# A change to a kernel

A Trainium2 kernel in raw Bass. Each change is traced through the code before it is run; then its result is given, and at the end why.

## The inputs

The reference program's inputs, by name, type and shape:

~~~text
L0_attn_x: float32 [2, 512, 256]
L0_attn_w_qkv: float32 [768, 256]
L0_attn_w_out: float32 [256, 256]
L0_ffn_Wg: float32 [16, 256]
L0_ffn_W1: float32 [16, 176, 256]
L0_ffn_W3: float32 [16, 176, 256]
L0_ffn_W2: float32 [16, 256, 176]
L0_ffn_Ws1: float32 [352, 256]
L0_ffn_Ws3: float32 [352, 256]
L0_ffn_Ws2: float32 [256, 352]
L0_c: float32 [2, 256]
L0_wmod: float32 [256, 1536]
L1_attn_Wq: float32 [256, 256]
L1_attn_bq: float32 [256]
L1_attn_Wk: float32 [16, 256]
L1_attn_bk: float32 [16]
L1_attn_Wv: float32 [16, 256]
L1_attn_bv: float32 [16]
L1_attn_Wo: float32 [256, 256]
L1_attn_bo: float32 [256]
L1_ffn_w12: float32 [8, 256, 256]
L1_ffn_w3: float32 [8, 256, 128]
L1_ffn_router_w: float32 [8, 256]
L1_ffn_expert_bias: float32 [8]
L1_ffn_sw1: float32 [1024, 256]
L1_ffn_sw2: float32 [1024, 256]
L1_ffn_sw3: float32 [256, 1024]
L1_c: float32 [2, 256]
L1_wmod: float32 [256, 1536]
~~~

## The kernel

This version passes the check below. Parts that the changes do not touch are left out, as marked.

~~~python
from contextlib import ExitStack
import numpy as np
import concourse.bass as bass
from concourse import mybir
F32 = mybir.dt.float32
F32R = mybir.dt.float32r
I32 = mybir.dt.int32
ACT = mybir.ActivationFunctionType
ALU = mybir.AluOpType
X = mybir.AxisListType.X
P = 128
B, S, D = 2, 512, 256
KC = D // P
NT = S // P
# ... lines 15 to 36 left out
EXPERTS = [16, 8]
# ... lines 38 to 46 left out
EARLY = 2
EU = 2 * EARLY
CONSTS = 27
RSQRT_MAGIC = float(0x5F3759DF)
def build(nc, io, out):
    ctx = ExitStack()
    with ctx:
# ... lines 54 to 57 left out
        PS = ctx.enter_context(nc.psum_tensor("PS", [P, 8, 512], F32))
        qk0_scr = nc.dram_tensor("qk0_scr", [UNITS, ROWS, 2, S], F32, kind="Internal").ap()
        q1_scr = nc.dram_tensor("q1_scr", [UNITS, ROWS, S], F32, kind="Internal").ap()
        k1_scr = nc.dram_tensor("k1_scr", [B, 2, DH, S], F32, kind="Internal").ap()
        mx_scr = [nc.dram_tensor(f"mx{l}_scr", [UNITS, 2, S], F32, kind="Internal").ap() for l in range(2)]
        x = sb("x", [P, B, NT, D])
        ident = sb("ident", [P, P])
        identR = sb("identR", [P, P], F32R)
        maskR = sb("maskR", [P, 5 * KEYS0 + 3 * P], F32R)
        mask0 = [maskR[:, 0:2 * KEYS0], maskR[:, KEYS0:3 * KEYS0]]
        mask0T = maskR[:, 3 * KEYS0:5 * KEYS0]
        mask1 = maskR[:, 5 * KEYS0:5 * KEYS0 + 2 * P]
        mask1T = maskR[:, 5 * KEYS0 + 2 * P:]
        headmask = sb("headmask", [P, H])
        zeroR = sb("zeroR", [P, P], F32R)
        tri = sb("tri", [P, 16, 16])
        esel = sb("esel", [P, P + 1])
        ct = sb("ct", [P, 2, KC, B])
        sc = sb("sc", [P, 2, KC, B])
        wmod = [sb(f"wmod{l}", [P, KC, 6 * D]) for l in range(2)]
# ... lines 78 to 85 stand in the diff
        wout = [[sb(f"wout{l}_{n}", [P, OC, D], F32R) for n in ("hi", "lo")] for l in range(2)]
        wq1 = [sb(f"wq1_{n}", [P, KC, D], F32R) for n in ("hi", "lo")]
        wkv1 = sb("wkv1", [P, KC, P + DH])
        wg = [sb(f"wg{l}", [P, KC, EXPERTS[l]]) for l in range(2)]
        bq = sb("bq", [P, KC])
        bqs = sb("bqs", [P, KC])
        bk = sb("bk", [P, 1])
        bv = sb("bv", [P, DH])
        bo = sb("bo", [P, D])
        ebias = sb("ebias", [P, EXPERTS[1]])
        stats = sb("stats", [P, B, NT, 6])
        mv = sb("mv", [P, B, NT, 2])
        ve = sb("ve", [P, B, NT])
        rs = sb("rs", [P, B, NT])
        nt_ = sb("nt", [P, B, NT])
# ... lines 101 to 106 stand in the diff
        qF = w_raw[:, :, :].rearrange("p k n -> p (k n)").rearrange("p (m t) -> p m t", t=S)
        qk = [sb(f"qk_slot{s}", [P, 2 * S + WIN], F32R) for s in range(SLOTS)]
        k1 = sb("k1", [P, B, S], F32R)
        qm = [sb(f"q_masked{s}", [P, S], F32R) for s in range(SLOTS)]
        V = sb("V", [P, NT, UNITS, DH])
        Vs = [sb(f"V_slot{s}", [P, NT, VW]) for s in range(SLOTS)]
        V1 = sb("V1", [P, NT, B, VW])
        nmx = sb("nmx", [P, UNITS * NT])
        mxT = [sb(f"mxT_{n}", [H * NT, B, P], F32R) for n in ("hi", "lo")]
        pr = [sb(f"pr{s}", [P, SPAN1]) for s in range(2)]
        scb = [w.rearrange("p (n q) -> p n q", q=P) for w in (pr[0][:, 0:KC * B * P], hF[:, 0, 0, :])]
        o_parts = sb("o_parts", [P, 3, S])
        oF, oR, oN = (o_parts[:, i, :] for i in range(3))
        oT = [[w[:, :, :, :].rearrange("p k b t -> p (k b t)").rearrange("p (c t) -> p c t", t=S) for w in hR],
              [w[:, :, :] for w in qkR]]
        mask_raw = pr[1][:, 0:3 * KEYS0 + 3 * P]
        xnb = [xn[:, :, :], o_parts[:, 0:2, :].rearrange("p a t -> p (a t)").rearrange("p (t d) -> p t d", d=D)]
        ytmp = xn
# ... lines 125 to 127 left out
        masked = sb("masked", [P, B * NT, 16])
# ... lines 129 to 136 left out
        gact = [pr[b][:, 0:S] for b in range(B)]
        gu = [pr[b][:, S:2 * S] for b in range(B)]
        hid = [xn[:, 2 * b:2 * b + 2, :].rearrange("p t d -> p (t d)") for b in range(B)]
        hidR = [[qkR[a][:, b, :] for a in range(2)] for b in range(B)]
        in_names = ["ct", "wmod0a", "wmod0b", "wmod1", "x0", "x1", "wqkv", "ident", "mask", "csel", "tri", "esel", "headmask", "wout0", "wq1",
                    "wkv1", "wout1", "wg0", "wg1", "bq", "bk", "bv", "bo", "ebias"]
        loaded = {n: sem(f"ld_{n}") for n in in_names}
# ... lines 144 to 152 left out
        mod_ps = sem("mod_ps")
        modT_taken = sem("modT_taken")
        gate_taken = sem("gate_taken")
        shifts1_taken = sem("shifts1_taken")
# ... lines 157 to 173 left out
        o_first = sem("o_first")
        y_ps = sem("y_ps")
        x_new = sem("x_new")
        lg_ps = sem("lg_ps")
        z_ready = sem("z_ready")
        ez_ready = sem("ez_ready")
        cp_ready = sem("cp_ready")
        cT_ps = sem("cT_ps")
        cT_ready = sem("cT_ready")
        cB_ps = sem("cB_ps")
        cB_ready = sem("cB_ready")
        out_written = sem("out_written")
        at = []
        for l in range(2):
            at.append({n: sem(f"at{l}_{n}") for n in (
                "qk0", "qk1", "qk2", "qk3", "qm", "s", "mxd", "mt", "mhi", "mlo", "mw0", "mw1", "st", "p", "vs", "o", "oe", "den",
                "rd", "od", "oh", "ol")})
        ff = []
# ... lines 192 to 198 stand in the diff
        block = ctx.enter_context(nc.Block())
        @block.sync
        def _(sp):
            def load(name, dst, src):
                sp.dma_start(dst, src).then_inc(loaded[name], 16)
            load("ct", ct[:, :, :, :], io["ct"])
            for b in range(B):
                load(f"x{b}", x[:, b, :, :], io["x"][b * S:(b + 1) * S, :].rearrange("(t p) d -> p t d", p=P))
            w0 = io["wmod0"].rearrange("(k p) n -> p k n", p=P)
            load("wmod0a", wmod[0][:, :, 0:2 * D], w0[:, :, 0:2 * D])
            load("ident", ident[:, :], io["ident"])
            load("wqkv", w_raw[:, :, :], io["wqkv"].rearrange("k p n -> p k n"))
            load("wmod0b", wmod[0][:, :, 2 * D:], w0[:, :, 2 * D:])
            load("mask", mask_raw, io["mask"])
            load("csel", csel_raw, io["csel"])
            load("wmod1", wmod[1][:, :, :], io["wmod1"].rearrange("(k p) n -> p k n", p=P))
            load("tri", tri[:, :, :], io["tri"])
            load("headmask", headmask[:, :], io["headmask"])
# ... lines 217 to 249 left out
            def load_keys_major(l, g, s):
                if not (isinstance(g, int) and g == 0):
# ... lines 252 to 271 left out
            def load_ffn(l, p, s, i):
                if not (isinstance(p, int) and p == 0):
                    sp.wait_ge(ff[l]["split"], 2 * p + s - 1)
                sp.dma_start(fw[s][:, :], io[f"ffn{l}"][bass.ds(i, 1), :, :].rearrange("a p n -> (a p) n"))\
                    .then_inc(ff[l][f"w{s}"], 16)
# ... lines 277 to 308 left out
        def _(pool):
# ... lines 310 to 317 left out
            pool.wait_ge(loaded["ident"], 16)
            nc.gpsimd.tensor_copy(identR[:, :], ident[:, :]).then_inc(consts, 1)
            pool.wait_ge(loaded["mask"], 16)
# ... lines 321 to 323 left out
            pool.wait_ge(loaded["csel"], 16)
# ... lines 325 to 332 left out
            for name, pair, raw in (("wout0", wout[0], w_flat[:, 0:OC, :]), ("wq1", wq1, w_flat[:, 0:KC, :]),
                                    ("wout1", wout[1], w_flat[:, 0:OC, :])):
                pool.wait_ge(loaded[name], 16)
# ... lines 336 to 338 left out
            def ge(s, value):
                if not (isinstance(value, int) and value <= 0):
                    pool.wait_ge(s, value)
# ... lines 342 to 359 left out
                        out_low(l, b, g - 2)
                if l == 0:
                    pool.wait_ge(v_taken, 2 * B)
                    quad(0, None)
                    quad(1, None)
                for b, (start, end) in enumerate(((2, BQ + 2), (BQ + 2, QUADS))):
                    with pool.Fori(start, end) as g:
                        quad(g, b)
                out_low(l, B - 1, QUADS - 2)
                out_low(l, B - 1, QUADS - 1)
            def weights_low(l, i, s):
                f = ff[l]
                if isinstance(i, int) and i < 2:
                    pool.wait_ge(f[f"w{s}"], 16)
                    pool.wait_ge(f["hi_w"], i + 1)
                else:
                    pool.wait_ge(f["hi_w"], i + 1)
                nc.gpsimd.tensor_tensor(fwR[s][1], fw[s][:, :], fwR[s][0].bitcast(F32), ALU.subtract)\
# ... lines 378 to 385 stand in the diff
            for l in range(2):
                attention(l)
                for i in range(EARLY):
                    weights_low(l, i, i)
                for u in range(EU):
                    early_unit(l, u, u % 2)
                    if u >= EU - 2:
                        weights_low(l, u, u % 2)
                with pool.Fori(EARLY, TILES[l] // 2) as p:
                    for s in range(2):
                        weights_low(l, 2 * p + s, s)
                if TILES[l] % 2:
                    weights_low(l, TILES[l] - 1, 0)
        @block.tensor
        def _(pe):
            def ge(s, value):
                if not (isinstance(value, int) and value <= 0):
                    pe.wait_ge(s, value)
# ... lines 404 to 407 left out
                    for a, b in PASSES:
                        ins = nc.tensor.matmul(dst, left(a, c), right(b, c), start=n == 0, stop=n == total - 1)
                        n += 1
                return ins
            def shifts(l, j, bank):
                col = (0, 1, 3, 4)[j // 2] * D + (j % 2) * P
                for k in range(KC):
                    ins = nc.tensor.matmul(PS[:, bank, (l * 8 + j) * B:(l * 8 + j + 1) * B], wmod[l][:, k, col:col + P],
                                           sc[:, l, k, :], start=k == 0, stop=k == KC - 1)
                return ins
            pe.wait_ge(sc_done, 1)
            pe.wait_ge(loaded["wmod0a"], 16)
            for j in range(4):
                ins = shifts(0, j, 7)
            ins.then_inc(mod_ps, 1)
            def shifts_rest0():
                pe.wait_ge(loaded["wmod0b"], 16)
                pe.wait_ge(q0F_ready, 4)
# ... lines 426 to 436 stand in the diff
                    pe.wait_ge(v_taken, 2 * B)
                else:
                    pe.wait_ge(loaded["wmod1"], 16)
                for g in range(2):
                    for b in range(B):
                        col = (2, 5)[g] * D
                        for k in range(KC):
                            ins = nc.tensor.matmul(PS[:, GATE_BANK[l] + g, b * D:(b + 1) * D],
                                                   scb[l][:, k * B + b, :],
                                                   wmod[l][:, k, col:col + D], start=k == 0, stop=k == KC - 1)
                ins.then_inc(mod_ps, 1)
            def norm_transposes(n):
                for b in range(B):
# ... lines 450 to 457 stand in the diff
                                                      xnb[b][:, t, c * P:(c + 1) * P], ident[:, :])
                    ins.then_inc(xt_ready, 1)
            norm_transposes(0)
            BANK0 = ((0, 1, 2, 3, 4, 5), (5, 6, 7, 5, 6, 7))
            def project0(b, m):
                if m == 0:
                    pe.wait_ge(hl_ready, 2 * b + 2)
                    pe.wait_ge(wqkv_ready, 1)
                if b and m == 0:
                    pe.wait_ge(v_taken, 2)
                if b and m >= 3:
                    pe.wait_ge(q0F_ready, m - 2)
                bank = BANK0[b][m]
                if m < 4:
                    product(PS[:, bank, :], lambda a, c: wqkv[a][:, c, m * P:(m + 1) * P],
                            lambda a, c: hR[a][:, c, b, :], KC).then_inc(proj, 1)
                    return
# ... lines 475 to 480 left out
            def project1(b, m):
                if m == 0:
                    pe.wait_ge(hl_ready, 2 * (4 + b) + 2)
                    if b == 0:
                        pe.wait_ge(x_new, 4)
                        pe.wait_ge(loaded["wkv1"], 16)
# ... lines 487 to 493 left out
                elif m == 2:
                    for c in range(KC):
                        ins = nc.tensor.matmul(PS[:, bank, :], wkv1[:, c, 0:P], hF[:, c, b, :],
                                               start=c == 0, stop=c == KC - 1)
                else:
                    for t in range(NT):
                        for c in range(KC):
                            ins = nc.tensor.matmul(PS[:, bank, t * DH:(t + 1) * DH], hF[:, c, b, t * P:(t + 1) * P],
# ... lines 502 to 538 left out
            def maxima_pass(l, beside):
# ... lines 540 to 544 left out
                for b in range(B):
                    pe.wait_ge(qhi, (0, 4 * B)[l] + (4, 3)[l] * (b + 1))
                    for s in range(SLOTS):
                        scores(l, BQ * b, s, b)
                        for work in beside[b][s]:
# ... lines 550 to 584 left out
            def values(l, g, s, b):
# ... lines 586 to 609 left out
            def values_pass(l):
                def second(g, b):
                    for s in range(SLOTS):
                        if s < SLOTS - 2:
                            keys_major(l, g, s + 2, b)
                        elif isinstance(g, int) and g == BQ - 1:
                            keys_major(l, g + 1, s + 2 - SLOTS, 1)
                        elif not (isinstance(g, int) and g == QUADS - 1):
                            keys_major(l, g + 1, s + 2 - SLOTS, b)
                        if s == 0 and not (isinstance(g, int) and g == 0):
                            denominators(l, g - 1)
                        values(l, g, s, b)
# ... lines 622 to 650 left out
            def logits(l):
                E = EXPERTS[l]
                pe.wait_ge(loaded[f"wg{l}"], 16)
                for b in range(B):
                    pe.wait_ge(h_ready[b], 2 * (2 * l + 1) + 2)
                    for t in range(NT):
                        for c in range(KC):
                            ins = nc.tensor.matmul(PS[:, LOGIT_BANK, (b * NT + t) * E:(b * NT + t + 1) * E],
                                                   hF[:, c, b, t * P:(t + 1) * P], wg[l][:, c, :],
                                                   start=c == 0, stop=c == KC - 1)
                ins.then_inc(lg_ps, 1)
            def combine_rows(l):
                pe.wait_ge(cp_ready, l + 1)
                for b in range(B):
                    for t in range(NT):
                        ins = nc.tensor.transpose(PS[0:SELK, 6 + b, t * P:(t + 1) * P], cparts[:, b, t, :], ident[:, :])
                    ins.then_inc(cT_ps, 1)
            def combine_table(l, h):
                for b in range(B):
                    if h == 0:
                        pe.wait_ge(cT_ready, 2 * l + 2)
                    else:
                        pe.wait_ge(cB_ready, b + 1)
                    nc.tensor.matmul(PS[:, 6 + b, :], cselR[:, h, :], cT[:, b, :], start=True, stop=True)\
                        .then_inc(cB_ps, 1)
            def zero(*banks):
                for bank in banks:
                    nc.tensor.matmul(PS[:, bank, :], zeroR[:, :], maskR[:, 0:S], start=True, stop=True)
# ... lines 679 to 687 stand in the diff
                        ge(f["early_lo"], u + 1)
                    else:
                        ge(f["lo"], u + 1 - EU)
                    for t in range(NT):
                        for i, (a, w) in enumerate(PASSES):
                            ins = nc.tensor.matmul(PS[:, 2 * b + t // 2, (t % 2) * D:(t % 2 + 1) * D],
                                                   hidR[b][a][:, t * P:(t + 1) * P], fwR[s][w][:, 2 * D:],
                                                   start=False, stop=True, skip_group_check=True)
                    ins.then_inc(f["w2"], 1)
                def up(p, s, b):
                    u = 4 * p + 2 * s + b
                    if b == 0:
                        ge(f["split"], 2 * p + s + 1)
                    for i, name in enumerate("gu"):
                        if i == 0:
                            ge(f["silu"], u)
# ... lines 704 to 710 stand in the diff
                                lambda a, c: hR[a][:, c, b, :], KC).then_inc(f[name], 1)
                def pair(p):
                    for s in range(2):
                        up(p, s, 0)
                        if s == 1:
                            down(p, 0, 1)
                        else:
                            down(p - 1, 1, 1)
                        up(p, s, 1)
                        down(p, s, 0)
                up(0, 0, 0)
                up(0, 0, 1)
                up(0, 1, 0)
                down(0, 0, 0)
                up(0, 1, 1)
                down(0, 0, 1)
                down(0, 1, 0)
                up(1, 0, 0)
# ... lines 729 to 731 left out
                combine_table(l, 0)
                down(1, 0, 0)
                if HALVES[l] > 1:
                    combine_table(l, 1)
                up(1, 1, 0)
                down(1, 0, 1)
                up(1, 1, 1)
                down(1, 1, 0)
                with pe.Fori(2, TILES[l] // 2) as p:
                    pair(p)
                p = TILES[l] // 2
                if TILES[l] % 2:
                    up(p, 0, 0)
                    down(p - 1, 1, 1)
                    up(p, 0, 1)
                    down(p, 0, 0)
                    down(p, 0, 1)
                else:
# ... lines 750 to 762 stand in the diff
            maxima_pass(1, ([[lambda m=m: project1(1, m)] for m in range(4)], [[]] * SLOTS))
            pe.wait_ge(k1_loaded, 16 * 2 * B)
            values_pass(1)
            out_projection(1)
            zero(0, 1, 2, 3)
            norm_transposes(3)
            logits(1)
            ffn(1)
        @block.scalar
        def _(act):
            def ge(s, value):
                if not (isinstance(value, int) and value <= 0):
                    act.wait_ge(s, value)
            act.wait_ge(loaded["ct"], 16)
            nc.scalar.activation(sc[:, :, :, :], ct[:, :, :, :], ACT.Silu).then_inc(sc_done, 1)
            def gates(l):
                act.wait_ge(mod_ps, l + 3)
                bank = GATE_BANK[l]
                for g in range(2):
                    nc.scalar.activation(gate[:, l, g, :, :].rearrange("p b d -> p (b d)"), PS[:, bank + g, :],
                                         ACT.Copy, scale=2.0).then_inc(gate_taken, 1)
            def norm(n):
# ... lines 785 to 790 left out
                for b in range(B):
                    if b:
                        act.wait_ge(xt_ready, 2 * n + 2)
                        act.wait_ge(modT_taken, (1, 2, 4, 4)[n])
                        for c in range(KC):
                            nc.scalar.activation(hF[:, c, 1, :], PS[:, 6 + c, :], ACT.Identity,
                                                 bias=modT[:, l, j + c, 1:2], scale=modT[:, l, j + 2 + c, 1:2])\
                                .then_inc(h_ready[1], 1)
                    for c in range(KC):
                        act.wait_ge(h_ready[b], 2 * n + c + 1)
                        nc.scalar.activation(hR[0][:, c, b, :], hF[:, c, b, :], ACT.Copy).then_inc(hi_ready, 1)
            act.wait_ge(loaded["wqkv"], 16)
            nc.scalar.activation(wqkv[0][:, :, :], w_raw[:, :, :], ACT.Copy).then_inc(wqkv_high, 1)
            norm(0)
            def mask_q(l, b, g, s):
# ... lines 806 to 809 left out
                nc.scalar.activation(qm[s][:, :], qkR[0][:, bass.ds(head // 2, 1), :].rearrange("p m t -> p (m t)").bitcast(F32),
                                     ACT.Copy, scale=headmask[:, bass.ds(4 * head + s, 1)]).then_inc(a["qm"], 1)
            def mask_first(l, b):
                act.wait_ge(qhi, (0, 4 * B)[l] + (4, 3)[l] * b + 2)
                act.wait_ge(loaded["headmask"], 16)
# ... lines 815 to 820 left out
            def max_high(l, b):
                a = at[l]
                act.wait_ge(a["mt"], b + 1)
                nc.scalar.activation(mxT[0][:, b, :], PS[0:H * NT, MAX_BANK[l], 0:P], ACT.Copy).then_inc(a["mhi"], 1)
# ... lines 825 to 828 left out
            def take_v(b):
                for i in range(2):
                    act.wait_ge(proj, 6 * b + 4 + i + 1)
                    for j in range(2):
                        ins = nc.scalar.activation(
                            V[:, 2 * i + j, b * H:(b + 1) * H, 0:DH],
                            PS[:, 4 + 2 * b + i, j * D:(j + 1) * D].rearrange("p (h d) -> p h d", d=DH), ACT.Copy)
                    ins.then_inc(v_taken, 1)
            for m in range(4):
                act.wait_ge(proj, m + 1)
                nc.scalar.activation(qkR[0][:, m, :], PS[:, m, :], ACT.Copy, scale=SCALE if m < 2 else 1.0).then_inc(qhi, 1)
            mask_first(0, 0)
            take_v(0)
            for m in range(4):
                act.wait_ge(proj, 6 + m + 1)
                nc.scalar.activation(q0F[:, m, :], PS[:, (5, 6, 7, 5)[m], :], ACT.Copy, scale=SCALE if m < 2 else 1.0)\
# ... lines 845 to 848 left out
            for m in range(4):
                act.wait_ge(scr0_written[m], 16 * 4)
                act.wait_ge(q0F_ready, m + 1)
                nc.scalar.activation(qkR[0][:, m, :], q0F[:, m, :], ACT.Copy).then_inc(qhi, 1)
# ... lines 853 to 873 left out
            def out_high(l, b, g):
                ge(at[l]["od"], g + 1)
                nc.scalar.activation(oT[b][0][:, bass.ds(g - BQ * b, 1), :].rearrange("p c t -> p (c t)"), oN[:, :],
                                     ACT.Copy).then_inc(at[l]["oh"], 1)
# ... lines 878 to 891 left out
            def take_rows(l):
                for b in range(B):
                    act.wait_ge(cT_ps, 2 * l + b + 1)
                    nc.scalar.activation(cT[:, b, :], PS[0:SELK, 6 + b, :], ACT.Copy).then_inc(cT_ready, 1)
            def take_table(l):
                for i in range(HALVES[l] * B):
                    act.wait_ge(cB_ps, l * HALVES[0] * B + i + 1)
                    nc.scalar.activation(cB[i % B][i // B], PS[:, 6 + i % B, :], ACT.Copy).then_inc(cB_ready, 1)
            def weights_high(l, p, s):
                f = ff[l]
                i = 2 * p + s
                ge(f[f"w{s}"], 16 * (p + 1))
                if isinstance(i, int) and i < 2:
                    if l:
                        act.wait_ge(ff[0]["w2"], 2 * TILES[0])
                else:
                    ge(f["w2"], 2 * (i - 1))
                nc.scalar.activation(fwR[s][0], fw[s][:, :], ACT.Copy).then_inc(f["hi_w"], 1)
            def ffn(l):
                f = ff[l]
                def silu(u, b):
                    ge(f["g"], u + 1)
                    nc.scalar.activation(gact[b], PS[:, 4, :], ACT.Silu).then_inc(f["silu"], 1)
                def high(u, b):
                    ge(f["w2"], u - 1)
                    nc.scalar.activation(hidR[b][0], hid[b], ACT.Copy).then_inc(f["hi"], 1)
# ... lines 918 to 925 stand in the diff
                    if isinstance(u, int) and u < EU + B:
                        ge(f["early_hid"], u - 1)
                    else:
                        ge(f["gu"], u - 1 - EU)
                    silu(u, b)
                    if routed:
                        ge(f["hid"], u + 1 - 2 * SHT[l])
                    else:
                        ge(f["gu"], u + 1 - EU)
                    high(u, b)
                def pair(p, one, following, kind=None, beside=(None, None)):
                    for s in range(2):
                        for b in range(B):
                            u = 4 * p + 2 * s + b
                            if one is unit:
                                unit(u, b, routed(l, p if kind is None else kind, s))
                            else:
                                one(u, b)
                            if s == 0 and beside[b]:
                                beside[b](l)
                            if b == 0 and (one is unit or s == 1) and (s == 0 or following):
                                weights_high(l, p + s, 1 - s)
                pair(0, early_unit, True)
                pairs = TILES[l] // 2
                pair(1, unit, True, beside=(take_rows, take_table))
                for start, end in SPANS[l]:
                    with act.Fori(start, end - (end == pairs)) as p:
                        pair(p, unit, True, start)
                pair(pairs - 1, unit, TILES[l] % 2)
                if TILES[l] % 2:
                    for b in range(B):
                        unit(4 * pairs + b, b, True)
            for i in range(2):
# ... lines 959 to 970 stand in the diff
            nc.scalar.activation(bqs[:, :], bq[:, :], ACT.Copy, scale=SCALE).then_inc(act_order, 1)
            act.wait_ge(act_order, 1)
            def take_q1(b):
                for m in range(3):
                    act.wait_ge(proj, 6 * B + 4 * b + m + 1)
                    bank = ((0, 1, 2), (7, 6, 7))[b][m]
                    bias, scale = (bqs[:, m:m + 1], SCALE) if m < 2 else (bk[:, :], 1.0)
                    nc.scalar.activation(qF[:, m, :], PS[:, bank, :], ACT.Identity, bias=bias, scale=scale).then_inc(qF_ready, 1)
            def q1_high(b):
                for m in range(3):
                    act.wait_ge(qF_ready, 3 * b + m + 1)
                    nc.scalar.activation(qkR[0][:, m, :], qF[:, m, :], ACT.Copy).then_inc(qhi, 1)
            take_q1(0)
            q1_high(0)
            mask_first(1, 0)
            act.wait_ge(qlo, 4 * B + 3)
            take_q1(1)
# ... lines 988 to 1005 left out
        def _(dve):
# ... lines 1007 to 1011 left out
            def ge(s, value):
                if not (isinstance(value, int) and value <= 0):
                    dve.wait_ge(s, value)
            tt, ts, stt = nc.vector.tensor_tensor, nc.vector.tensor_scalar, nc.vector.scalar_tensor_tensor
# ... lines 1016 to 1024 left out
            def norm(n):
                l, j = n // 2, 4 * (n % 2)
                dve.wait_ge(stats_done, B * (n + 1))
                for b in range(B):
                    for t in range(NT):
                        ins = nc.vector.bn_aggr(mv[:, b, t, :], stats[:, b, t, :])
                then(ins)
                v, r, w = ve[:, :, :], rs[:, :, :], nt_[:, :, :]
                then(ts(v, mv[:, :, :, 1], EPS, None, ALU.add))
                then(ts(r.bitcast(I32), v.bitcast(I32), 1, None, ALU.logical_shift_right))
                then(ts(r.bitcast(I32), r.bitcast(I32), -1.0, RSQRT_MAGIC, ALU.mult, ALU.add))
                for _ in range(3):
                    then(tt(w, r, r, ALU.mult))
                    then(stt(w, w, -0.5, v, ALU.mult, ALU.mult))
                    then(stt(r, w, 1.5, r, ALU.add, ALU.mult))
                stt(nm[:, :, :], mv[:, :, :, 0], -1.0, r, ALU.mult, ALU.mult).then_inc(rs_ready, 1)
                for t in range(NT):
                    ins = ts(xnb[0][:, t, :], x[:, 0, t, :], mv[:, 0, t, 0:1], rs[:, 0, t:t + 1], ALU.subtract, ALU.mult)
                ins.then_inc(xn_ready[0], 1)
                if n == 0:
# ... lines 1045 to 1050 stand in the diff
                       ALU.mult, ALU.add).then_inc(h_ready[0], 1)
                for b in range(B):
                    for c in range(KC):
                        dve.wait_ge(hi_ready, 2 * (2 * n + b) + c + 1)
                        tt(hR[1][:, c, b, :], hF[:, c, b, :], hR[0][:, c, b, :].bitcast(F32), ALU.subtract)\
                            .then_inc(hl_ready, 1)
            flatT = modT[:, :, :, :].rearrange("p l j b -> p (l j b)")
            def first_modulation():
                dve.wait_ge(mod_ps, 1)
                then(nc.vector.tensor_copy(flatT[:, 0:4 * B], PS[:, 7, 0:4 * B]))
                scales = modT[:, 0, 2:4, :]
                ts(scales, scales, 1.0, None, ALU.add).then_inc(modT_taken, 1)
                dve.wait_ge(modT_taken, 1)
            def modulation_rest0():
                dve.wait_ge(mod_ps, 2)
                then(nc.vector.tensor_copy(flatT[:, 4 * B:8 * B], PS[:, 5, 4 * B:8 * B]))
                scales = modT[:, 0, 6:8, :]
                ts(scales, scales, 1.0, None, ALU.add).then_inc(modT_taken, 1)
                dve.wait_ge(modT_taken, 2)
            def modulation1():
                dve.wait_ge(shifts1_taken, 1)
                for j in (2, 6):
                    scales = modT[:, 1, j:j + 2, :]
                    ts(scales, scales, 1.0, None, ALU.add).then_inc(modT_taken, 1)
                dve.wait_ge(modT_taken, 4)
            def gate_steps(l):
                g = gate[:, l, :, :, :].rearrange("p g b d -> p (g b d)")
                dve.wait_ge(gate_taken, 2 * (l + 1))
                ts(gsign, g, 0.0, 0.5, ALU.is_ge, ALU.subtract)
                then(stt(gabs, g, -1.0, g, ALU.mult, ALU.max))
                then(stt(g, gabs, 0.5, gsign, ALU.max, ALU.mult))
            for b in range(B):
                dve.wait_ge(loaded[f"x{b}"], 16)
# ... lines 1084 to 1101 left out
            def max_low(l, b):
                a = at[l]
                dve.wait_ge(a["mhi"], b + 1)
                tt(mxT[1][:, b, :], PS[0:H * NT, MAX_BANK[l], 0:P], mxT[0][:, b, :].bitcast(F32), ALU.subtract)\
# ... lines 1106 to 1111 left out
            def divide(l, g):
# ... lines 1113 to 1117 left out
                tt(oN[:, :], oF[:, :], oR[:, :], ALU.mult).then_inc(a["od"], 1)
# ... lines 1119 to 1134 left out
            for m in range(4):
                dve.wait_ge(qhi, m + 1)
                stt(qkR[1][:, m, :], PS[:, m, :], SCALE if m < 2 else 1.0, qkR[0][:, m, :].bitcast(F32),
                    ALU.mult, ALU.subtract).then_inc(qlo, 1)
            maxima_first(0, 0)
            maxima_rest(0, 0)
            for m in range(4):
                dve.wait_ge(qhi, 4 + m + 1)
                tt(qkR[1][:, m, :], q0F[:, m, :], qkR[0][:, m, :].bitcast(F32), ALU.subtract).then_inc(qlo, 1)
# ... lines 1144 to 1148 left out
            gate_steps(0)
            spread_silu(1)
            outputs_pass(0)
            def gated(b, l, which, banks, done, count):
                for i in range(2):
                    dve.wait_ge(done, count(i))
                    y = PS[:, banks + i, :].rearrange("p (t d) -> p t d", d=D)
                    tmp = ytmp[:, 2 * i:2 * i + 2, :]
                    if l == 1 and which == 0:
                        dve.wait_ge(loaded["bo"], 16)
                        then(tt(tmp, y, bo[:, :].unsqueeze(1).to_broadcast([P, 2, D]), ALU.add))
                        y = tmp
                    then(tt(tmp, y, gate[:, l, which, b, :].unsqueeze(1).to_broadcast([P, 2, D]), ALU.mult))
                    ins = tt(x[:, b, 2 * i:2 * i + 2, :], x[:, b, 2 * i:2 * i + 2, :], tmp, ALU.add)
                ins.then_inc(x_new, 1)
                if (l, which) != (1, 1):
                    dve.wait_ge(x_new, B * (2 * l + which) + b + 1)
                    statistics(b)
# ... lines 1167 to 1181 stand in the diff
            def combine_parts(c, E):
                rows = cparts[:, :, :, :].rearrange("p b t k -> p (b t) k")
                then(nc.vector.tensor_copy(cR[:, :, 0:E], c))
                hi = cR[:, :, 0:E].bitcast(F32)
                nc.vector.tensor_copy(rows[:, :, 0:E], hi)
                tt(rows[:, :, 16:16 + E], c, hi, ALU.subtract).then_inc(cp_ready, 1)
            def router0():
                E, G, T = EXPERTS[0], 4, B * NT
                dve.wait_ge(loaded["tri"], 16)
                dve.wait_ge(lg_ps, 1)
                raw = PS[:, LOGIT_BANK, 0:T * E].rearrange("p (t e) -> p t e", e=E)
                then(nc.vector.tensor_reduce(r4[0][:, :], raw, X, ALU.max))
                tt(lg[:, :, :], raw, r4[0][:, :].unsqueeze(2).to_broadcast([P, T, E]), ALU.subtract).then_inc(z_ready, 1)
                dve.wait_ge(ez_ready, 1)
                then(nc.vector.tensor_reduce(r4[1][:, :], ez[:, :, :], X, ALU.add))
                then(nc.vector.reciprocal(r4[1][:, :], r4[1][:, :]))
                then(tt(prob[:, :, :], ez[:, :, :], r4[1][:, :].unsqueeze(2).to_broadcast([P, T, E]), ALU.mult))
                p4 = prob[:, :, :].rearrange("p t (g e) -> p t g e", e=E // G)
                then(nc.vector.tensor_reduce(gs[:, :, :], p4, X, ALU.max))
                chosen = ranks(gs[:, :, :], 2, G, tri)
                spread = chosen.unsqueeze(3).to_broadcast([P, T, G, E // G])
                m4 = masked[:, :, :].rearrange("p t (g e) -> p t g e", e=E // G)
# ... lines 1204 to 1210 stand in the diff
                E, T = EXPERTS[1], B * NT
                dve.wait_ge(loaded["ebias"], 16)
                dve.wait_ge(ez_ready, 2)
                s = ez[:, :, 0:E]
                then(tt(masked[:, :, 0:E], s, ebias[:, :].unsqueeze(1).to_broadcast([P, T, E]), ALU.add))
                chosen = ranks(masked[:, :, 0:E], 2, E, tri)
                then(tt(prob[:, :, 0:E], s, chosen, ALU.mult))
                then(nc.vector.tensor_reduce(r4[0][:, :], prob[:, :, 0:E], X, ALU.add))
# ... lines 1219 to 1228 stand in the diff
                    if half is not None:
                        ge(f["gu"], u + 1 - EU)
                        tt(hid[b], gu[b], cB[b][half], ALU.mult).then_inc(f["hid"], 1)
                    ge(f["hi"], u + 1)
                    tt(hidR[b][1], hid[b], hidR[b][0].bitcast(F32), ALU.subtract).then_inc(f["lo"], 1)
                def pair(p, kind):
                    for s in range(2):
                        half = (s + SHT[l]) % HALVES[l] if routed(l, kind, s) else None
                        for b in range(B):
                            if half is not None and isinstance(p, int) and b == 0:
                                dve.wait_ge(cB_ready, sum(HALVES[:l + 1]) * B)
                            unit(4 * p + 2 * s + b, b, half)
                pair(1, 1)
                dve.wait_ge(cB_ready, sum(HALVES[:l + 1]) * B)
                for start, end in SPANS[l]:
                    with dve.Fori(start, end) as p:
                        pair(p, start)
                if TILES[l] % 2:
                    for b in range(B):
                        unit(4 * (TILES[l] // 2) + b, b, (TILES[l] - 1 - SHT[l]) % HALVES[l])
                for b in range(B):
                    gated(b, l, 1, 2 * b, f["w2"], lambda i: 2 * TILES[l] - 1 + b)
# ... lines 1251 to 1260 stand in the diff
            def q1_low(b):
                for m in range(3):
                    dve.wait_ge(qhi, 4 * B + 3 * b + m + 1)
                    tt(qkR[1][:, m, :], qF[:, m, :], qkR[0][:, m, :].bitcast(F32), ALU.subtract).then_inc(qlo, 1)
            def take_v1(b):
                dve.wait_ge(proj, 6 * B + 4 * b + 4)
                tt(V1[:, :, b, 0:DH], PS[:, (3, 6)[b], 0:NT * DH].rearrange("p (t d) -> p t d", d=DH),
                   bv[:, :].unsqueeze(1).to_broadcast([P, NT, DH]), ALU.add).then_inc(v1_taken, 1)
            q1_low(0)
            take_v1(0)
            maxima_first(1, 0)
            take_v1(1)
            maxima_rest(1, 0)
            q1_low(1)
            maxima_first(1, 1)
            max_low(1, 0)
            maxima_rest(1, 1)
            max_low(1, 1)
# ... lines 1279 to 1283 left out
def shape_tables():
# ... lines 1285 to 1293 left out
    tri = np.broadcast_to(np.tril(np.ones((16, 16)), -1), (P, 16, 16)).astype(np.float32)
# ... lines 1295 to 1299 left out
    return {"ident": np.eye(P, dtype=np.float32), "mask": mask, "tri": np.ascontiguousarray(tri), "esel": esel,
# ... lines 1301 to 1314 left out
def kernel(**inputs):
# ... lines 1316 to 1319 left out
    arrays = {
# ... lines 1321 to 1323 left out
        "wmod0": i["L0_wmod"], "wmod1": i["L1_wmod"],
# ... lines 1325 to 1344 left out
~~~

## The check

Each version is built for the chip and then run in the instruction-level simulator with its race detector on. The run must end, and the outputs must be finite and agree with the reference within bounds. A version can fail by a data race, a semaphore race, a deadlock, NaN or inf, wrong values, a read of memory that it has not written, or a refusal by the build. The simulator fills memory that was never written with NaN and refuses most reads of bytes that still belong to an earlier tile.

## Change 1, to the kernel above

~~~diff
--- before.py
+++ after.py
@@ -78,8 +78,6 @@
         modT = sb("modT", [P, 2, 8, B])
         gate = sb("gate", [P, 2, 2, B, D])
         gsign, gabs = (wmod[0][:, :, :].rearrange("p k n -> p (k n)")[:, i * 2 * B * D:(i + 1) * 2 * B * D] for i in range(2))
-        cmpA, cmpB = (wmod[l][:, :, :].rearrange("p k n -> p (k n)")[:, 0:B * NT * 16 * 16]
-                      .rearrange("p (t a b) -> p t a b", a=16, b=16) for l in range(2))
         w_raw = sb("w_raw", [P, KC, 3 * D])
         w_flat = w_raw[:, :, :].rearrange("p k n -> p (k n)").rearrange("p (c n) -> p c n", n=D)
         wqkv = [sb(f"wqkv_{n}", [P, KC, 3 * D], F32R) for n in ("hi", "lo")]
@@ -101,6 +99,9 @@
         nm = sb("nm", [P, B, NT])
         xn = sb("xn", [P, NT, D])
         hF = sb("hF", [P, KC, B, S])
+        cmpA, cmpB = (w.rearrange("p (t a b) -> p t a b", a=16, b=16)
+                      for w in (wmod[0][:, :, :].rearrange("p k n -> p (k n)")[:, 0:B * NT * 16 * 16],
+                                hF[:, :, :, :].rearrange("p k b t -> p (k b t)")))
         hR = [sb(f"h_{n}", [P, KC, B, S], F32R) for n in ("hi", "lo")]
         qkR = [sb(f"qk_{n}", [P, 4, S], F32R) for n in ("hi", "lo")]
         q0F = hF[:, :, :, :].rearrange("p k b t -> p (k b) t")
@@ -192,7 +193,7 @@
         for l in range(2):
             ff.append({n: sem(f"ff{l}_{n}") for n in (
                 "w0", "w1", "hi_w", "split", "g", "u", "silu", "gu", "hid", "hi", "lo", "w2",
-                "early_u", "early_hid", "early_lo")})
+                "early_hid", "early_lo")})
         SPANS = [[(2, TILES[0] // 2)], [(2, SHT[1] // 2), (SHT[1] // 2, TILES[1] // 2)]]
         def routed(l, p, s):
             return 2 * p + s >= SHT[l]
@@ -378,8 +379,6 @@
                     .then_inc(f["split"], 1)
             def early_unit(l, u, b):
                 f = ff[l]
-                pool.wait_ge(f["early_u"], u + 1)
-                nc.gpsimd.tensor_tensor(hid[b], gact[b], gu[b], ALU.mult).then_inc(f["early_hid"], 1)
                 pool.wait_ge(f["hi"], u + 1)
                 nc.gpsimd.tensor_tensor(hidR[b][1], hid[b], hidR[b][0].bitcast(F32), ALU.subtract)\
                     .then_inc(f["early_lo"], 1)
@@ -426,11 +425,10 @@
                 for j in range(4, 8):
                     ins = shifts(0, j, 5)
                 ins.then_inc(mod_ps, 1)
-            def shifts1(js):
-                pe.wait_ge(loaded["wmod1"], 16)
-                for j in js:
-                    ins = shifts(1, j, 0)
-                return ins
+            def shifts1():
+                for j in range(8):
+                    ins = shifts(1, j, 7)
+                ins.then_inc(mod_ps, 1)
             def gates(l):
                 pe.wait_ge(scb_done, l + 1)
                 if l == 0:
@@ -450,8 +448,8 @@
                     pe.wait_ge(xn_ready[b], n + 1)
                     if n == 0:
                         pe.wait_ge(loaded["ident"], 16)
-                        if b == 1:
-                            pe.wait_ge(modT_taken, 1)
+                    if b == 1 and n in (0, 2):
+                        pe.wait_ge((modT_taken, shifts1_taken)[n // 2], 1)
                     for c in range(KC):
                         for t in range(NT):
                             ins = nc.tensor.transpose(PS[:, 4 + 2 * b + c, t * P:(t + 1) * P],
@@ -679,9 +677,6 @@
             def ffn(l):
                 f = ff[l]
                 pe.wait_ge(hl_ready, 2 * (2 * (2 * l + 1) + 1) + 2)
-                if l == 0:
-                    pe.wait_ge(shifts1_taken, 1)
-                    zero(0)
                 def down(p, s, b):
                     u = 4 * p + 2 * s + b
                     if isinstance(u, int) and u < EU:
@@ -704,7 +699,7 @@
                         elif isinstance(u, int) and u == 0:
                             pe.wait_ge((z_ready, ez_ready)[l], l + 1)
                         elif isinstance(u, int) and u <= EU:
-                            ge(f["early_u"], u)
+                            ge(f["early_hid"], u)
                         else:
                             ge(f["gu"], u - EU)
                         product(PS[:, 4 + i, :], lambda a, c: fwR[s][a][:, i * D + c * P:i * D + (c + 1) * P],
@@ -750,13 +745,13 @@
                     down(p - 1, 1, 1)
             out_projection(0)
             gates(1)
-            shifts1(range(4))
+            zero(0, 3)
             norm_transposes(1)
-            shifts1(range(4, 8)).then_inc(mod_ps, 1)
             pe.wait_ge(gate_taken, 4)
-            zero(1, 2, 3)
+            zero(1, 2)
             logits(0)
             ffn(0)
+            shifts1()
             norm_transposes(2)
             for m in range(4):
                 project1(0, m)
@@ -918,8 +913,6 @@
                 def early_unit(u, b):
                     ge(f["early_hid"], u - 1)
                     silu(u, b)
-                    ge(f["u"], u + 1)
-                    nc.scalar.activation(gu[b], PS[:, 5, :], ACT.Copy).then_inc(f["early_u"], 1)
                     ge(f["early_hid"], u + 1)
                     high(u, b)
                 def unit(u, b, routed):
@@ -959,12 +952,12 @@
                 weights_high(0, 0, i)
             gates(1)
             norm(1)
-            act.wait_ge(mod_ps, 5)
-            nc.scalar.activation(modT[:, 1, :, :].rearrange("p j b -> p (j b)"), PS[:, 0, 8 * B:2 * 8 * B], ACT.Copy)\
-                .then_inc(shifts1_taken, 1)
             act.wait_ge(z_ready, 1)
             nc.scalar.activation(ez[:, :, :], lg[:, :, :], ACT.Exp).then_inc(ez_ready, 1)
             ffn(0)
+            act.wait_ge(mod_ps, 5)
+            nc.scalar.activation(modT[:, 1, :, :].rearrange("p j b -> p (j b)"), PS[:, 7, 8 * B:2 * 8 * B], ACT.Copy)\
+                .then_inc(shifts1_taken, 1)
             norm(2)
             act.wait_ge(loaded["bq"], 16)
             act.wait_ge(loaded["bk"], 16)
@@ -1045,6 +1038,8 @@
                     dve.wait_ge(wqkv_high, 1)
                     tt(wqkv[1][:, :, :], w_raw[:, :, :], wqkv[0][:, :, :].bitcast(F32), ALU.subtract).then_inc(wqkv_ready, 1)
                     first_modulation()
+                if n == 2:
+                    modulation1()
                 dve.wait_ge(xt_ready, 2 * n + 1)
                 for c in range(KC):
                     ts(hF[:, c, 0, :], PS[:, 4 + c, :], modT[:, l, j + 2 + c, 0:1], modT[:, l, j + c, 0:1],
@@ -1167,15 +1162,25 @@
             def add_attention(l):
                 for b in range(B):
                     gated(b, l, 0, 4 + 2 * b, y_ps, lambda i: 4 * l + 2 * b + i + 1)
-            def ranks(values, k, m, tril):
+            def early_product(l, u):
+                f = ff[l]
+                ge(f["early_lo"], u - 1)
+                dve.wait_ge(f["silu"], u + 1)
+                dve.wait_ge(f["u"], u + 1)
+                tt(hid[u % 2], gact[u % 2], PS[:, 5, :], ALU.mult).then_inc(f["early_hid"], 1)
+            def ranks(values, k, m, tril, beside=lambda i: None):
                 A, Bv = cmpA[:, :, 0:m, 0:m], cmpB[:, :, 0:m, 0:m]
                 shape = [P, B * NT, m, m]
                 own = values.unsqueeze(3).to_broadcast(shape)
                 other = values.unsqueeze(2).to_broadcast(shape)
                 tt(A, other, own, ALU.is_gt)
+                beside(0)
                 then(tt(Bv, other, own, ALU.is_equal))
+                beside(1)
                 then(tt(Bv, Bv, tril[:, 0:m, 0:m].unsqueeze(1).to_broadcast(shape), ALU.mult))
+                beside(2)
                 then(tt(A, A, Bv, ALU.add))
+                beside(3)
                 then(nc.vector.tensor_reduce(rank[:, :, 0:m], A, X, ALU.add))
                 then(ts(rank[:, :, 0:m], rank[:, :, 0:m], float(k), None, ALU.is_lt))
                 return rank[:, :, 0:m]
@@ -1204,7 +1209,7 @@
                 then(tt(m4, p4, spread, ALU.mult))
                 then(tt(m4, m4, spread, ALU.add))
                 then(ts(masked[:, :, :], masked[:, :, :], -1.0, None, ALU.add))
-                chosen = ranks(masked[:, :, :], 4, E, tri)
+                chosen = ranks(masked[:, :, :], 4, E, tri, lambda i: early_product(0, i))
                 then(tt(masked[:, :, :], prob[:, :, :], chosen, ALU.mult))
                 combine_parts(masked[:, :, :], E)
             def router1():
@@ -1219,10 +1224,15 @@
                 then(ts(r4[0][:, :], r4[0][:, :], 1e-9, None, ALU.add))
                 then(nc.vector.reciprocal(r4[0][:, :], r4[0][:, :]))
                 then(tt(masked[:, :, 0:E], prob[:, :, 0:E], r4[0][:, :].unsqueeze(2).to_broadcast([P, T, E]), ALU.mult))
+                early_product(1, 0)
                 combine_parts(masked[:, :, 0:E], E)
+                for u in range(1, EU):
+                    early_product(1, u)
             def ffn(l):
                 f = ff[l]
                 def unit(u, b, half):
+                    if isinstance(u, int) and u < EU + B:
+                        dve.wait_ge(f["early_lo"], u - 1)
                     ge(f["silu"], u + 1)
                     ge(f["u"], u + 1)
                     tt(hid[b] if half is None else gu[b], gact[b], PS[:, 5, :], ALU.mult).then_inc(f["gu"], 1)
@@ -1251,10 +1261,9 @@
             add_attention(0)
             norm(1)
             router0()
-            modulation1()
-            gate_steps(1)
             ffn(0)
             norm(2)
+            gate_steps(1)
             dve.wait_ge(loaded["bv"], 16)
             dve.wait_ge(loaded["esel"], 16)
             dve.wait_ge(consts, CONSTS)
~~~

### Trace

1. The hunks, in order.
- `cmpA` stays in `wmod[0]`. `cmpB` moves from `wmod[1]` to all of `hF`.
- Semaphore `early_u` is dropped.
- Pool's `early_unit` loses its wait and the product. The subtract into `hidR[b][1]` stays.
- `shifts1` now does all eight j in bank 7, with its `mod_ps` increment inside.
- `norm_transposes` gains a `shifts1_taken` wait for n=2, b=1.
- PE `ffn` loses the wait and `zero(0)`. In `up`, bank 5 is now guarded by `early_hid`.
- The PE main line gets `zero(0, 3)` early and `zero(1, 2)` after `gate_taken`, with `shifts1()` after `ffn(0)`.
- Act loses the copy into `gu`. Its modT copy moves after `ffn(0)` and reads bank 7.
- DVE calls `modulation1` inside `norm(2)`, gains `early_product`, gives `ranks` a `beside` argument, adds `early_lo` waits in `unit`, and runs `gate_steps(1)` after `norm(2)`.

2. Does `cmpB` fit? B*NT*16*16 = 2048 floats. `hF` is 2*2*512 = 2048 per partition. The rearrangement to (t 16 16) is exact, and no SBUF is added.

3. Is `hF` dead when `ranks` writes it? Its readers in norm(1) are Act's `hR[0]` copies, DVE's own low parts, and PE's logits. DVE waited `hi_ready` through 8 before the low parts. `router0` does `dve.wait_ge(lg_ps, 1)`, set by the last logits matmul, and PE matmuls complete in order. The first `ranks(gs...)` comes later still. In `router1`, `ez_ready` 2 comes from the activation of the logits, whose lines are left out; it must read the finished bank.

4. Who writes `hF` next? In norm(2) DVE writes half b=0 itself. Act writes half b=1 after `modT_taken` 4, which DVE increments after the ranks. That handover is ordered. Nothing printed reads `hF` between the ranks and norm(2).

5. The early units, run by hand for l=0, EU=4.
- PE up(0): g=1 first; bank 5 waits `z_ready` 1, then u=1. Act silu(0) gives silu=1 and Act then waits `early_hid` 1.
- DVE is in the second `ranks`. It issues tt(A), then `early_product(0,0)`: silu 1, u 1, product, early_hid=1. Act high(0) gives hi=1, and Pool gives early_lo=1.
- PE up(1): silu 1, bank 5 at early_hid 1. DVE product 1 follows with no effective `early_lo` wait.
- PE up(2) needs early_hid 2. Product 2 waits early_lo 1, which Pool's unit 0 supplies.
- PE down(0) needs early_lo 1. up(3) needs silu 3 and early_hid 3. down(1) needs early_lo 2, giving w2=2.
- Act after unit 2 runs `weights_high(l, 1, 0)`, which needs w2 of 2. PE reaches that through up(3), needing silu 3 and early_hid 3, both already given before Act's high(2).
- Product 3 waits early_lo 2, silu 4, u 4. Pool's order is unit 2, weights_low 2 (hi_w 3), unit 3, weights_low 3 (hi_w 4), and each has its producer.

6. Can `router0` starve PE? PE's `combine_rows` waits `cp_ready` 1, which comes after the second `ranks` and all four products. None of the four products needs PE beyond down(1), which follows up(3). up(4) waits early_hid 4, which is also given. No cycle closes.

7. Layer 1: `early_product(1, 0)` stands before `combine_parts` and products 1 to 3 after it. Product 0 needs silu 1 from Act's ffn(1), which follows `ez_ready` 2. up(0) waits the same `ez_ready`. `cp_ready` 2 needs only product 0.

8. Buffer reuse in the products. Product u overwrites `hid[u%2]` of u-2, whose readers are Act high and Pool. early_lo u-1 means Pool finished u-2, and Pool had waited `hi` u-1, so both readers are covered. Units 4 and 5 wait early_lo 3 and 4 through `u < EU + B`. Act overwrites `gact` only after early_hid u-1, also at u=4 and 5. `hid` is in `xn`: PE's b=0 transposes finished at `xt_ready` 3, awaited by DVE.

9. Operands: the product takes one SBUF and one PSUM input, within the VectorE limit of one PSUM tensor. Bank 5 passes between PE and DVE alone, by `u` one way and `early_hid` the other. The Trainium skill's page on PSUM calls two engines on one bank and quadrant an error; this handshake prevents it. Act no longer reads bank 5 in the early units, so dropping `early_u` leaves no wait behind.

10. Does an unsynchronised tt(A) hurt across `beside`? A is read only by tt(A, A, Bv), after two `then` calls on later DVE instructions. The products touch neither A nor Bv, so they insert no new dependence.

11. Is bank 3 free at `zero(0, 3)`? Previously it was zeroed after `gate_taken` 4, and the value of `GATE_BANK[1]` is left out. Gates write two adjacent banks, and old code put shifts in bank 0 beside them. The attention users of banks 0 to 3 end before `out_projection`; layer 1 zeroes all four straight after `out_projection(1)`. Only a gate in bank 3 would break this, and no printed line puts one there. `zero(1, 2)` still follows the gate wait.

12. Bank 7 for `shifts1`. Its last layer 0 user is `combine_table`, read by Act's `take_table`. DVE waits all of `cB_ready` before routed units and PE's later downs wait `lo`, so PE is behind Act's read. Each j group starts and stops before the next one, so a start clearing the bank's bits harms no open group; the bits clear, not the data. Columns 16 to 31 match Act's `8 * B:2 * 8 * B`.

13. Does anything overwrite bank 7 before Act takes it? `norm_transposes(2)` at b=1 uses banks 6 and 7 and waits `shifts1_taken` 1 first. The b=0 part uses 4 and 5. `mod_ps` counts 1, 2, 3, 4 (gates 1), 5 (shifts1), as Act expects.

14. Is there a cycle around norm(2)? DVE waits `shifts1_taken`, Act waits `mod_ps` 5, and PE issues shifts1 right after its last downs of ffn(0). DVE gives `rs_ready` and `xn_ready[0]` before `modulation1`, so Act's part of norm(2) can follow. Act's hF writes wait modT_taken 4, given there. This chain runs one way.

15. `wmod[1]` must now survive ffn(0). `cmpB` was its known overlay and is gone. The declaration of `cB` is left out, so it is not guessed at. `wmod[0]` keeps `cmpA`, `gsign` and `gabs`, all DVE scratch. `gate_steps(1)` still precedes `add_attention(1)`, the first reader of that gate.

16. Weighing: no printed line yields a fault. The riskiest new access is PE's bank 7 write and its reuse by transposes, closed by `pe.wait_ge((modT_taken, shifts1_taken)[n // 2], 1)`. The remaining doubt lies in unseen aliases of `wmod[1]` and in bank 3. The forecast is that this version passes.

Verdict before the run: it passes the check (chance of passing: 83 in 100).

### Result

The version passed the check.

## Why change 1 passed

A near version failed with a data race:

~~~text
RaceCondition: Single-core race (core 0)
WRITE(xn) without proper synchronization with prior op READ(xn) which is Pool instruction #81, but this WRITE is only synchronized with Pool instructions through #80.
Prior Instruction I-728 :  PL TensorTensor wait:S[ff0_hi]>=1 out=[dt.float32r@qk_lo_set:[[2048, 128], [1, 512]]] in=[dt.float32@xn_set:[[1024, 128], [1, 512]], dt.float32@qk_hi_set:[[2048, 128], [1, 512]]] op=AluOpType.subtract  update:S[ff0_early_lo]++1
[cut]
~~~

From that version to this one:

~~~diff
--- before.py
+++ after.py
@@ -1165,4 +1165,5 @@
             def early_product(l, u):
                 f = ff[l]
+                ge(f["early_lo"], u - 1)
                 dve.wait_ge(f["silu"], u + 1)
                 dve.wait_ge(f["u"], u + 1)
@@ -1231,4 +1232,6 @@
                 f = ff[l]
                 def unit(u, b, half):
+                    if isinstance(u, int) and u < EU + B:
+                        dve.wait_ge(f["early_lo"], u - 1)
                     ge(f["silu"], u + 1)
                     ge(f["u"], u + 1)
~~~

The weak spot is the reuse of `hid[b]`, which lies in `xn`. `early_product(l, u)` on DVE writes `hid[u % 2]`. Pool's `early_unit` still reads that buffer for unit u-2 through `nc.gpsimd.tensor_tensor(hidR[b][1], hid[b], ...)`, and then increments `early_lo`.

For u=2, `silu` and `u` do not cover that read. They need `silu` 3 and `u` 3, but PE runs `up(0, 1, 0)` before `down(0, 0, 0)`, the first wait on `early_lo`. Act's read is covered, because its unit 0 `high` precedes its later `silu` on an in-order engine.

`ge(f["early_lo"], u - 1)` closes it: product 2 waits for 1, product 3 for 2. In `unit`, units 4 and 5 wait for 3 and 4.

The near version lacks both waits. Its message names the Pool read I-728, with `wait:S[ff0_hi]>=1` and an `early_lo` update, so it is unit 0's subtract, Pool #81, while the `xn` write is ordered only through #80. The writer is not printed; it is likely product 2. The deciding rule, that a rewrite needs a wait reaching the last reader on another engine, comes from the message and the code.

The trace in hindsight. The forecast was right. Step 8 decided it: `early_lo` u-1 covers Pool's read of u-2, and units 4 and 5 wait for 3 and 4.

Step 10 is false in "A is read only by tt(A, A, Bv)": `tensor_reduce(rank[:, :, 0:m], A, X, ALU.add)` reads A too, after one more `then`.

The waits of step 5, `mod_ps` 5 in step 13, `hi_ready` 8 in step 3 and columns 16 to 31 in step 12 recount correctly.

Steps 7 (`ez_ready` 2), 10 (the body of `then`), 11 (`GATE_BANK[1]`) and 15 (where `cB` lies, and the place of `add_attention(1)`) rested on left-out lines. The pass settles those doubts for the simulator only; a chip run is not run.

To carry over. When a product moves to another engine, list every reader of its double-buffered output and check that the new writer's waits cover each of them two units back, including in the first units after the early phase ends.
